# A change to a kernel

A Trainium2 kernel in raw Bass. Each change is traced through the code before it is run; then its result is given, and at the end why.

## The inputs

From the reference program:

~~~python
kernel_name = 'mk_decoder_postln_d2_seqx_r8_a44d4e'
~~~

The reference program's inputs, by name, type and shape:

~~~text
x: float32 [32, 128, 128]
ctx_1024: float32 [32, 128, 128]
mask_BxS2_bk0: bool [32, 128]
mask_Bx1xSxS2_ik1: int32 [32, 1, 128, 128]
L0_attn_Wk: float32 [128, 128]
L0_attn_Wv: float32 [128, 128]
L0_attn_Wr: float32 [128, 128]
L0_attn_Wo: float32 [128, 128]
L0_attn_spatial_decay: float32 [128]
L0_attn_spatial_first: float32 [128]
L0_attn_mix_k: float32 [128]
L0_attn_mix_v: float32 [128]
L0_attn_mix_r: float32 [128]
L0_xattn_sa_wq: float32 [128, 1024]
L0_xattn_sa_wk: float32 [128, 1024]
L0_xattn_sa_wv: float32 [128, 1024]
L0_xattn_sa_wo: float32 [1024, 128]
L0_xattn_sa_bo: float32 [128]
L0_xattn_ca_wq: float32 [128, 1024]
L0_xattn_ca_wk: float32 [128, 1024]
L0_xattn_ca_wv: float32 [128, 1024]
L0_xattn_ca_wo: float32 [1024, 128]
L0_xattn_ca_bo: float32 [128]
L0_xattn_ln1_g: float32 [128]
L0_xattn_ln1_b: float32 [128]
L0_xattn_ln2_g: float32 [128]
L0_xattn_ln2_b: float32 [128]
L0_xattn_ln3_g: float32 [128]
L0_xattn_ln3_b: float32 [128]
L0_xattn_fc1_w: float32 [128, 512]
L0_xattn_fc1_b: float32 [512]
L0_xattn_fc2_w: float32 [512, 128]
L0_xattn_fc2_b: float32 [128]
L0_ffn_norm_weight: float32 [128]
L0_ffn_gate_w: float32 [8, 128]
L0_ffn_w1: float32 [8, 256, 128]
L0_ffn_b1: float32 [8, 256]
L0_ffn_w2: float32 [8, 128, 256]
L0_ffn_b2: float32 [8, 128]
L1_attn_Wq: float32 [128, 128]
L1_attn_bq: float32 [128]
L1_attn_Wk: float32 [128, 128]
L1_attn_bk: float32 [128]
L1_attn_Wv: float32 [128, 128]
L1_attn_bv: float32 [128]
L1_attn_Wo: float32 [128, 128]
L1_attn_bo: float32 [128]
L1_xattn_Wq: float32 [128, 128]
L1_xattn_bq: float32 [128]
L1_xattn_Wk: float32 [128, 128]
L1_xattn_bk: float32 [128]
L1_xattn_Wv: float32 [128, 128]
L1_xattn_bv: float32 [128]
L1_xattn_Wo: float32 [128, 128]
L1_ffn_gate_w: float32 [8, 128]
L1_ffn_w1: float32 [8, 128, 448]
L1_ffn_w2: float32 [8, 448, 128]
L1_ffn_w3: float32 [8, 128, 448]
~~~

## The kernel

This version passes the check below. Parts that the changes do not touch are left out, as marked.

~~~python
from contextlib import ExitStack
import concourse.bass as bass
from concourse import mybir
F32 = mybir.dt.float32
BF16 = mybir.dt.bfloat16
ALU = mybir.AluOpType
ACT = mybir.ActivationFunctionType
AX = mybir.AxisListType
B, T, D = 32, 128, 128
NB = 4
NIT = B // NB
W = NB * T
# ... lines 13 to 20 left out
FF = 512
E0, HID = 8, 256
E1, F1, CAP = 8, 448, int(T * 2 / 8 * 1.25)
# ... lines 24 to 35 left out
def build(nc, ins, out):
    ctx = ExitStack()
    with ctx:
        def sb(name, shape, dt=F32):
            return ctx.enter_context(nc.sbuf_tensor(name, shape, dt))
        def sem(name):
            return ctx.enter_context(nc.semaphore(name))
        bank = [ctx.enter_context(nc.psum_tensor(f"bank{i}", [128, BANK], F32)) for i in range(8)]
        X = sb("X", [128, B, D])
        C = sb("C", [128, B, D])
        H = sb("H", [128, B, D])
        X4 = X[:].rearrange("p (i b) d -> p i (b d)", b=NB)
        C4 = C[:].rearrange("p (i b) d -> p i (b d)", b=NB)
        H4 = H[:].rearrange("p (i b) d -> p i (b d)", b=NB)
        ident = sb("ident", [128, 128])
# ... lines 51 to 75 left out
        gate1 = sb("gate1", [128, E1])
# ... lines 77 to 81 left out
        wff = sb("wff", [128, 2 * FF + 2 * E0 * HID])
        fc1 = wff[:, 0:FF]
        fc2 = wff[:, FF:2 * FF].rearrange("p (t m) -> p t m", m=D)
        w1_l0 = wff[:, 2 * FF:2 * FF + E0 * HID].rearrange("p (e f) -> p e f", e=E0)
        w2_l0 = wff[:, 2 * FF + E0 * HID:].rearrange("p (e t m) -> p e t m", e=E0, m=D)
# ... lines 87 to 105 left out
        loaded = {k: sem("loaded_" + k) for k in ("ident", "consts", "x_first", "x", "rwkv", "mix", "ctx", "small", "attention", "ff", "mask", "rows",
# ... lines 107 to 110 left out
        class rk:
            xT = sem("rk_xT")
# ... lines 113 to 121 left out
        class rp:
            mixed = sem("rp_mixed")
            v_sb = sem("rp_v_sb")
            num = sem("rp_num")
            den = sem("rp_den")
            normed = sem("rp_normed")
        class at:
# ... lines 129 to 134 left out
            v_sb = sem("at_v_sb")
# ... lines 136 to 148 left out
            normed = sem("at_normed")
            gained = sem("at_gained")
            affine = sem("at_affine")
        class ff:
# ... lines 153 to 161 left out
            normed = sem("ff_normed")
# ... lines 163 to 165 left out
        class g0:
            stats = sem("g0_stats")
            rstd = sem("g0_rstd")
            tokens = sem("g0_tokens")
            tT = sem("g0_tT")
            tT_sb = sem("g0_tT_sb")
            logits = sem("g0_logits")
# ... lines 173 to 187 left out
        class l1:
# ... lines 189 to 206 left out
            v_sb = sem("l1_v_sb")
# ... lines 208 to 211 left out
            normed = sem("l1_normed")
        class lx:
            mask_in_even = sem("lx_mask_in_even")
            mask_in_odd = sem("lx_mask_in_odd")
            mask_f = sem("lx_mask_f")
            turned = sem("lx_turned")
            turned_sb = sem("lx_turned_sb")
            vq = sem("lx_vq")
            q_sb = sem("lx_q_sb")
            k = sem("lx_k")
            k_sb = sem("lx_k_sb")
            v_sb = sem("lx_v_sb")
            scores = sem("lx_scores")
            silu = sem("lx_silu")
            masked = sem("lx_masked")
            pv = sem("lx_pv")
            heads_sb = sem("lx_heads_sb")
            out_ready = sem("lx_out_ready")
            res_sum = sem("lx_res_sum")
            stats = sem("lx_stats")
            normed = sem("lx_normed")
# ... lines 233 to 239 stand in the diff
            chosen = sem("g1_chosen")
            counts = sem("g1_counts")
        class m1:
            zeroed = sem("m1_zeroed")
            onehot = sem("m1_onehot")
            combine = sem("m1_combine")
            disp = sem("m1_disp")
            combT = sem("m1_combT")
            up = sem("m1_up")
            silu = sem("m1_silu")
            hidden = sem("m1_hidden")
            down = sem("m1_down")
            down_sb = sem("m1_down_sb")
            outT = sem("m1_outT")
            y = sem("m1_y")
            six_read = sem("m1_six_read")
            seven_read = sem("m1_seven_read")
            stats = sem("m1_stats")
            rstd = sem("m1_rstd")
            normed = sem("m1_normed")
# ... lines 260 to 262 left out
        def need(eng, s, count):
            if count > 0:
                eng.wait_ge(s, count)
# ... lines 266 to 295 left out
        def idle_passes(n, o):
            for _ in range(n):
                nc.tensor.transpose(o[:, 0:T], ident[:], ident[:])
        def rwkv_pe(pe):
            def turn(g):
                for b in range(NB):
                    last = nc.tensor.transpose(bank[7 * g][:, b * T:(b + 1) * T], X[:, NB * g + b, :], ident[:])
                last.then_inc(rk.xT, 1)
# ... lines 304 to 331 left out
        def rwkv_act(act):
            for g in range(AHEAD):
                act.wait_ge(rk.xT, g + 1)
                src = bank[7 * g][:, :].rearrange("p (b t) -> p b t", b=NB)
                nc.scalar.activation(flat(rk_xT[g]), bank[7 * g][:, :], ACT.Copy)
                nc.scalar.activation(rk_xx[g][0:32, :, 1:T], src[0:32, :, 0:T - 1], ACT.Copy)
                nc.scalar.activation(rk_xx[g][32:64, :, 0:T - 1], src[32:64, :, 1:T], ACT.Copy)
                nc.scalar.activation(rk_xx[g][64:128], src[64:128], ACT.Copy).then_inc(rk.shift_sb, 1)
# ... lines 340 to 345 left out
        def rwkv_dve(dve):
# ... lines 347 to 377 left out
            def normal(g):
                dve.wait_ge(rk.rstd, g + 1)
                for b in range(NB):
                    nc.vector.tensor_scalar(X[:, NB * g + b, :], rk_res[g][:, b, :], rk_mv[g][:, b, 0:1],
# ... lines 382 to 461 left out
        def attention_pe(pe):
# ... lines 463 to 465 left out
            def project(step, place, u, piece):
                (wq, wk, _, _), xT, cT = values(u)
                o = ring(step, place)
                for j in range(4):
                    t = 4 * (piece % 2) + j
                    w, src = ((wq, xT), (wk, cT))[piece // 2]
# ... lines 472 to 478 left out
            def turn(step, place, u, g):
                need(pe, at.scaled, 4 * u + g + 1)
                o = ring(step, place)
                for h in range(GH):
                    last = nc.tensor.transpose(o[:, h * T:(h + 1) * T], at_probs[:, g, h, :], ident[:])
                last.then_inc(at.probsT, 1)
            def weigh(step, place, u, half):
                need(pe, at.probsT_sb, 4 * u + 2 * half + 2)
                need(pe, at.v_sb, 2 * u + half + 1)
# ... lines 488 to 510 left out
            def turn_tokens(step, place, u):
# ... lines 512 to 515 left out
                else:
                    need(pe, rp.normed, b // TWO - FIRST_PAIR + 1)
                last = nc.tensor.transpose(o[:, 0:T], (X, H)[a][:, b, :], ident[:])
                if a == 1:
                    last = nc.tensor.transpose(o[:, T:2 * T], C[:, b, :], ident[:])
# ... lines 521 to 528 left out
            def pair_tokens(i, o):
                for b in range(TWO):
                    last = nc.tensor.transpose(o[:, b * T:(b + 1) * T], X[:, TWO * (FIRST_PAIR + i) + b, :], ident[:])
                last.then_inc(rk.xT, 1)
# ... lines 533 to 546 left out
            def hidden_in(g, o):
                pe.wait_ge(at.affine, order[1, NB * g + NB - 1] + 1)
                for b in range(NB):
                    last = nc.tensor.transpose(o[:, b * T:(b + 1) * T], H[:, NB * g + b, :], ident[:])
# ... lines 551 to 561 left out
            def tokens_in(o):
                pe.wait_ge(g0.tokens, 1)
                for b in range(NB):
                    last = nc.tensor.transpose(o[:, b * T:(b + 1) * T], g0_t[:, b, :], ident[:])
                last.then_inc(g0.tT, 1)
            def logits(o):
                pe.wait_ge(g0.tT_sb, 1)
                for b in range(NB):
                    last = nc.tensor.matmul(o[:, b * E0:(b + 1) * E0], g0_tT[0][:, b * T:(b + 1) * T],
                                            gate0[:, :], start=True, stop=True)
                last.then_inc(g0.logits, 1)
            def shares_in(o):
                pe.wait_ge(g0.combine, 1)
                for b in range(NB):
                    last = nc.tensor.transpose(o[:, b * T:(b + 1) * T], combine0[0][:, b, :], ident[:])
                last.then_inc(g0.cT, 1)
            def early(u, o):
# ... lines 579 to 589 left out
                if u == LOGITS_AT:
                    logits(o)
# ... lines 592 to 606 left out
            def pair_read(step):
                for after, read, counted in ((0, rk.shift_sb, AHEAD), (1, rk.exps, AHEAD), (2, rp.v_sb, 0), (7, rk.res_sum, AHEAD)):
# ... lines 609 to 611 left out
            for u in range(-2, UNITS + 1):
                now, nxt, old, far = 0 <= u < UNITS, 0 <= u + 1 < UNITS, 0 <= u - 1, u + 2 < UNITS
                if old:
# ... lines 615 to 617 left out
                    need(pe, at.v_sb, 2 * min(u, UNITS - 1) + 2)
# ... lines 619 to 629 left out
                if nxt:
                    need(pe, at.xT_sb, min(u + 2, UNITS))
                    need(pe, at.v_sb, 2 * u + 1)
# ... lines 633 to 636 left out
                    if u == 0:
                        need(pe, at.v_sb, 2)
# ... lines 639 to 668 left out
                if u >= 0:
                    need(pe, at.v_sb, 2 * min(u + 1, UNITS - 1) + 1)
# ... lines 671 to 675 left out
        def attention_act(act):
# ... lines 677 to 683 left out
            def project(step, place, u, piece):
# ... lines 685 to 688 left out
                nc.scalar.activation(dst.rearrange("p t n -> p (t n)"), ring(step, place)[:, :], ACT.Copy,
                                     scale=DH0 ** -0.5 if piece < 2 else 1.0).then_inc(at.qk_sb, 1)
            def turned(step, place, u, g):
                act.wait_ge(at.probsT, 4 * u + g + 1)
                need(act, at.pv, 2 * u)
                nc.scalar.activation(at_probsT[:, g, :, :].rearrange("p h t -> p (h t)"), ring(step, place)[:, :],
                                     ACT.Copy).then_inc(at.probsT_sb, 1)
            def pair_shift(i, src):
                act.wait_ge(rk.xT, AHEAD + i + 1)
                act.wait_ge(rk.v, AHEAD + i)
                src = src[:, 0:TWO * T].rearrange("p (b t) -> p b t", b=TWO)
                nc.scalar.activation(rp_xT, src, ACT.Copy)
                nc.scalar.activation(rp_xx[0:32, :, 1:T], src[0:32, :, 0:T - 1], ACT.Copy)
                nc.scalar.activation(rp_xx[32:64, :, 0:T - 1], src[32:64, :, 1:T], ACT.Copy)
                nc.scalar.activation(rp_xx[64:128], src[64:128], ACT.Copy).then_inc(rk.shift_sb, 1)
# ... lines 704 to 710 left out
            def pair_v(i, src):
                act.wait_ge(rk.v, AHEAD + i + 1)
                need(act, rp.num, i)
                nc.scalar.activation(flat(rp_v), src[:, 0:TWO * T], ACT.Copy).then_inc(rp.v_sb, 1)
            for u in range(-2, UNITS + 1):
# ... lines 716 to 734 left out
                if far:
                    n = 1 + unit(u + 2)[0]
                    act.wait_ge(at.xT_ready, u + 3)
                    nc.scalar.activation(at_xT[u % 2][:, 0:n, :].rearrange("p a t -> p (a t)"),
                                         ring(u, 13)[:, 0:n * T], ACT.Copy).then_inc(at.xT_sb, 1)
# ... lines 740 to 744 left out
                for g in range(2):
                    if u == HIDDEN_AT[g]:
                        act.wait_ge(ff.hT, g + 1)
                        nc.scalar.activation(ff_xT[g], o[:, :], ACT.Copy).then_inc(ff.hT_sb, 1)
# ... lines 749 to 753 left out
                if u == TOKENS_AT:
                    act.wait_ge(g0.tT, 1)
                    nc.scalar.activation(g0_tT[0], o[:, :], ACT.Copy).then_inc(g0.tT_sb, 1)
# ... lines 757 to 759 left out
                if u == SHARES_AT:
                    act.wait_ge(g0.cT, 1)
                    nc.scalar.activation(m0_cT, o[:, :], ACT.Copy).then_inc(g0.cT_sb, 1)
        def attention_dve(dve):
# ... lines 764 to 768 left out
            def greatest(u, g):
                dve.wait_ge(at.scores, 2 * u + g // 2 + 1)
                nc.vector.tensor_reduce(at_nmax[:, g, :], bank[g][:, :].rearrange("p (h t) -> p h t", h=GH),
                                        AX.X, ALU.max, negate=True).then_inc(at.maxes, 1)
# ... lines 773 to 785 left out
            def value(step, place, u, j):
                dve.wait_ge(at.v_ready, 2 * u + j + 1)
                nc.vector.tensor_copy(at_v[u % 2][:, j * 512:(j + 1) * 512], ring(step, place)[:, :])\
                    .then_inc(at.v_sb, 1)
            tt = nc.vector.tensor_tensor
            def pair_early(u):
                i = pair_at(u, 3)
                if i is not None:
                    dve.wait_ge(rk.exps, AHEAD + i + 1)
                    dve.wait_ge(rp.v_sb, i + 1)
# ... lines 796 to 837 left out
            def pair_late(u):
                i = pair_at(u, 9)
                if i is not None:
                    dve.wait_ge(rk.rstd, AHEAD + i + 1)
                    for b in range(TWO):
                        last = nc.vector.tensor_scalar(X[:, TWO * (FIRST_PAIR + i) + b, :], rp_res[:, b, :],
                                                       rp_mv[:, b, 0:1], rp_rstd[:, b:b + 1], ALU.subtract, ALU.mult)
                    last.then_inc(rp.normed, 1)
            def pair_residual(u):
                i = pair_at(u, 7)
                if i is not None:
                    dve.wait_ge(rk.y, AHEAD + i + 1)
                    b = TWO * (FIRST_PAIR + i)
                    tt(flat(rp_res), ring(u, 14)[:, 0:TWO * D], X[:, b:b + TWO, :].rearrange("p b d -> p (b d)"), ALU.add)\
# ... lines 852 to 905 left out
            for u in range(-2, UNITS + 1):
# ... lines 907 to 944 left out
                if old:
                    dve.wait_ge(at.rstd, u)
                    need(dve, at.gained, u - 2)
                    nc.vector.tensor_scalar(at_nrm[s], at_res[s], at_mv[s][:, 0:1], at_rstd[s][:, 0:1],
                                            ALU.subtract, ALU.mult).then_inc(at.normed, 1)
# ... lines 950 to 953 left out
        def attention_pool(pool):
            def biased(u):
# ... lines 956 to 959 left out
                else:
                    need(pool, rp.normed, b // TWO - FIRST_PAIR + 1)
                nc.gpsimd.tensor_tensor(at_xb[u % 2], (X, H)[a][:, b, :], rows[("sa_bo", "ca_bo")[a]][:, :], ALU.add)\
# ... lines 963 to 970 left out
            for u in range(UNITS):
# ... lines 972 to 989 left out
                pool.wait_ge(at.normed, u + 1)
# ... lines 991 to 1017 left out
        def top_two(dve, logits, best, eq, hot, top, rest, ranks=(0, 1)):
            nb = logits.shape[1]
# ... lines 1020 to 1022 left out
            for k in ranks:
                src = rest if k else logits
                nc.vector.tensor_reduce(best[:, k, :], src, AX.X, ALU.max)
# ... lines 1026 to 1030 left out
                nc.vector.tensor_reduce(top, eq, AX.X, ALU.max)
# ... lines 1032 to 1049 left out
        ff_xT = [r.take(W), None]
        ff_h = [[r.take(W) for _ in range(NFF)], None]
# ... lines 1052 to 1063 left out
        ff_h[1] = [r.take(W)]
        g0_tT = [r.take(W), None]
# ... lines 1066 to 1070 left out
        ff_xT[1] = r.take(W)
        ff_h[1] += [r.take(W) for _ in range(NFF - 1)]
# ... lines 1073 to 1075 left out
        m0_cT = r.take(W)
        m0_h = [r.take(NH0, W) for _ in range(2)]
        m0_res = [r.take(NB, D) for _ in range(2)]
        g0_tT[1] = r.take(W)
        combine0 = [wbig[:, 0:W].rearrange("p (b t) -> p b t", b=NB), r.take(NB, 128)]
        assert r.at <= RECURRENCE + 2 * 2 * T + 4 * NT0 * T
        EXPERTS = NIT * E0
# ... lines 1083 to 1100 left out
        def tail0_pe(pe):
            def hidden_in(g):
# ... lines 1103 to 1106 left out
                for b in range(NB):
                    last = nc.tensor.transpose(bank[6][:, b * T:(b + 1) * T], H[:, NB * g + b, :], ident[:])
# ... lines 1109 to 1124 left out
            def tokens_in(g):
                pe.wait_ge(g0.tokens, g + 1)
                pe.wait_ge(ff.gelu, NFF * (min(g + 1, NIT - 1) + 1))
                for b in range(NB):
                    last = nc.tensor.transpose(bank[6][:, b * T:(b + 1) * T], g0_t[:, b, :], ident[:])
                last.then_inc(g0.tT, 1)
            def logits(g):
                pe.wait_ge(g0.tT_sb, g + 1)
                pe.wait_ge(ff.res_sum, min(g + 1, NIT - 1) + 1)
                for b in range(NB):
                    last = nc.tensor.matmul(bank[7][:, b * E0:(b + 1) * E0], g0_tT[g % 2][:, b * T:(b + 1) * T],
                                            gate0[:, :], start=True, stop=True)
                last.then_inc(g0.logits, 1)
            def shares_in(g):
                pe.wait_ge(g0.combine, g + 1)
                for b in range(NB):
                    last = nc.tensor.transpose(bank[6][:, b * T:(b + 1) * T], combine0[g % 2][:, b, :], ident[:])
# ... lines 1142 to 1166 left out
            for n in range(NIT):
                first, second = n + 2 < NIT, 0 <= n + 1 < NIT
                for e in range(E0):
# ... lines 1170 to 1188 left out
                    if second and e == 4:
                        logits(n + 1)
# ... lines 1191 to 1194 left out
        def tail0_act(act):
            def hidden_in(g):
                act.wait_ge(ff.hT, g + 1)
                need(act, ff.up, NFF * (g - 1))
                nc.scalar.activation(ff_xT[g % 2], bank[6][:, :], ACT.Copy).then_inc(ff.hT_sb, 1)
# ... lines 1200 to 1204 left out
            def tokens_in(g):
                act.wait_ge(g0.tT, g + 1)
                need(act, m0.up, E0 * NH0 * (g - 1))
                nc.scalar.activation(g0_tT[g % 2], bank[6][:, :], ACT.Copy).then_inc(g0.tT_sb, 1)
# ... lines 1209 to 1211 left out
            def shares_in(g):
                act.wait_ge(g0.cT, g + 1)
                need(act, m0.bias, g)
                nc.scalar.activation(m0_cT, bank[6][:, :], ACT.Copy).then_inc(g0.cT_sb, 1)
# ... lines 1216 to 1221 left out
            for n in range(NIT):
                first, second = n + 2 < NIT, 0 <= n + 1 < NIT
# ... lines 1224 to 1244 left out
        def ff_normal(dve, g):
            dve.wait_ge(ff.rstd, g + 1)
            scaled(ff_site, ff_res, ff_res).then_inc(ff.normed, 1)
# ... lines 1248 to 1257 left out
        def route_tokens(dve, g):
            dve.wait_ge(g0.rstd, g + 1)
            need(dve, g0.tT, g)
            for b in range(NB):
                last = nc.vector.scalar_tensor_tensor(g0_t[:, b, :], X[:, NB * g + b, :], g0_site.rstd[:, b:b + 1],
                                                      rows["norm_w"][:, :], ALU.mult, ALU.mult)
            last.then_inc(g0.tokens, 1)
        def route_logits(dve, g, o):
            dve.wait_ge(g0.logits, g + 1)
# ... lines 1267 to 1285 left out
        def tail0_dve(dve):
# ... lines 1287 to 1318 left out
            for n in range(NIT + 1):
                first, second, now = n + 2 < NIT, 0 <= n + 1 < NIT, 0 <= n < NIT
# ... lines 1321 to 1367 left out
        def ff_affine(pool, g):
            pool.wait_ge(ff.normed, g + 1)
# ... lines 1370 to 1372 left out
        def tail0_pool(pool):
            for n in range(-1, NIT + 1):
                first, g = n + 2 < NIT, n + 2
# ... lines 1376 to 1428 left out
        def attn1_pe(pe):
            def tables():
                pe.wait_ge(l1.tables, 1)
                for k in range(4):
                    nc.tensor.transpose(bank[4][:, k * T:(k + 1) * T], l1_plain[:, k, :], ident[:])
                for k in range(2):
                    last = nc.tensor.transpose(bank[5][:, k * T:(k + 1) * T], l1_turn[:, k, :], ident[:])
                last.then_inc(l1.tables_ready, 1)
            def tokens(t):
                need(pe, l1.v_sb, min(t, B - 1) + 1)
                need(pe, l1.res_sum, t - 1)
                need(pe, l1.xT_sb, min(t + 3, B))
                nc.tensor.transpose(bank[7][:, 0:T], X[:, t + 3, :], ident[:]).then_inc(l1.turned, 1)
            def project(b):
                xT = l1_xT[b % 3]
                pe.wait_ge(l1.xT_sb, b + 1)
                need(pe, l1.turned_halves, b)
                for k, w in enumerate((w_l1[:, 0:D], l1_wturned[:, 0, :], w_l1[:, D:2 * D], l1_wturned[:, 1, :])):
                    last = nc.tensor.matmul(bank[6][:, k * T:(k + 1) * T], w, xT, start=True, stop=True)
# ... lines 1448 to 1457 left out
            def turn(b, g):
                pe.wait_ge(l1.probs, QUAD * b + g + 1)
                turned1(pe, b - (g < 2), (g - 2) % 4)
                for h in range(QUAD):
                    last = nc.tensor.transpose(ring1(b, g)[:, h * T:(h + 1) * T], l1_probs[b % 2][:, g, h, :], ident[:])
                last.then_inc(l1.probsT, 1)
            def weigh(b):
# ... lines 1465 to 1467 left out
                pe.wait_ge(l1.v_sb, min(b + 2, B))
# ... lines 1469 to 1490 left out
            for t in range(-3, B + 2):
# ... lines 1492 to 1499 left out
                if t + 3 < B:
                    tokens(t)
# ... lines 1502 to 1508 left out
        def attn1_act(act):
# ... lines 1510 to 1516 left out
            def turned(b, g):
                act.wait_ge(l1.probsT, QUAD * b + g + 1)
                need(act, l1.pv, b - 1)
                nc.scalar.activation(l1_probsT[b % 2][:, g, :, :].rearrange("p h t -> p (h t)"), ring1(b, g)[:, :],
                                     ACT.Copy).then_inc(l1.probsT_act, 1)
            def tokens(t):
                act.wait_ge(l1.turned, t + 4)
                nc.scalar.activation(l1_xT[(t + 3) % 3], bank[7][:, 0:T], ACT.Copy).then_inc(l1.xT_sb, 1)
            for t in range(-3, B + 1):
# ... lines 1526 to 1531 left out
                if t + 3 < B:
                    tokens(t)
# ... lines 1534 to 1538 left out
        def attn1_dve(dve):
            def greatest(b, g):
                dve.wait_ge(l1.scores, b + 1)
                nc.vector.tensor_reduce(l1_nmax[b % 2][:, g, :], bank[g][:, :].rearrange("p (h t) -> p h t", h=QUAD),
                                        AX.X, ALU.max, negate=True).then_inc(l1.maxes, 1)
# ... lines 1544 to 1562 left out
            def values(b):
# ... lines 1564 to 1567 left out
                nc.vector.tensor_tensor(l1_spots[b % 3], src, bias, ALU.add).then_inc(l1.v_sb, 1)
            def residual(b):
# ... lines 1570 to 1572 left out
                need(dve, l1.normed, b - 1)
# ... lines 1574 to 1592 left out
            nc.vector.tensor_reduce(l1_slot, headmask[:, :].rearrange("p (i s) -> p s i", s=QUAD), AX.X, ALU.max)
# ... lines 1594 to 1626 left out
        def attn1_pool(pool):
            def biased(b):
                need(pool, l1.res_sum, b - 1)
                nc.gpsimd.tensor_tensor(l1_xb[b % 2], X[:, b, :], rows["l1_bo"][:, :], ALU.add).then_inc(l1.xb_sb, 1)
# ... lines 1631 to 1638 left out
            def inv(b):
# ... lines 1640 to 1644 left out
                nc.gpsimd.tensor_scalar(X[:, b, :], l1_res[b % 2], l1_mv[b % 2][:, 0:1], l1_rstd[b % 2][:, 0:1],
                                        ALU.subtract, ALU.mult).then_inc(l1.normed, 1)
# ... lines 1647 to 1649 left out
                if 0 <= t + 2 < B:
                    keys(t + 2)
                if 0 <= t < B:
                    biased(t)
            pool.drain()
        r = Room()
        QUADS = 4
        lx_xcm = [r.take(3, T) for _ in range(4)]
        lx_mi = [r.take(NB, T).bitcast(mybir.dt.int32) for _ in range(2)]
        lx_mf = [r.take(NB, T) for _ in range(2)]
        lx_q = [r.take(QUADS, T) for _ in range(2)]
        lx_k = [r.take(T) for _ in range(2)]
        lx_v = [r.take(QUADS, D) for _ in range(4)]
        lx_w = [r.take(QUADS, QUADS, T) for _ in range(2)]
        lx_headsT = r.take(D)
        lx_res = [r.take(D) for _ in range(2)]
        lx_stats = r.take(6)
        lx_mv = [r.take(2) for _ in range(2)]
        lx_var = r.take(1)
        lx_rstd = [r.take(1) for _ in range(2)]
# ... lines 1670 to 1675 stand in the diff
                need(pe, lx.turned_sb, b)
                for k, src in enumerate((X[:, b, :], C[:, b, :], lx_mf[(b // NB) % 2][:, b % NB, :])):
                    last = nc.tensor.transpose(bank[4][:, k * T:(k + 1) * T], src, ident[:])
                last.then_inc(lx.turned, 1)
            def project(b):
                xT, cT = lx_xcm[b % 4][:, 0, :], lx_xcm[b % 4][:, 1, :]
                pe.wait_ge(lx.turned_sb, b + 1)
                need(pe, lx.q_sb, b)
                need(pe, lx.v_sb, b)
                nc.tensor.matmul(bank[5][:, 0:D], cT, w_l1x[:, 2, :], start=True, stop=True)
                nc.tensor.matmul(bank[5][:, D:D + T], w_l1x[:, 0, :], xT, start=True, stop=True).then_inc(lx.vq, 1)
            def key(b):
                pe.wait_ge(lx.turned_sb, b + 1)
                need(pe, lx.heads_sb, b - 2)
                need(pe, lx.k_sb, b)
                nc.tensor.matmul(bank[7][:, T:2 * T], w_l1x[:, 1, :], lx_xcm[b % 4][:, 1, :], start=True, stop=True)\
                    .then_inc(lx.k, 1)
            def score(b):
                pe.wait_ge(lx.q_sb, b + 1)
                pe.wait_ge(lx.k_sb, b + 1)
# ... lines 1696 to 1698 left out
                    last = nc.tensor.matmul(bank[i][:, :], lx_k[b % 2][p:p + 32, :],
                                            lx_q[b % 2][p:p + 32, :, :].rearrange("p s t -> p (s t)"),
                                            start=True, stop=True)
                last.then_inc(lx.scores, 1)
            def weigh(b):
                pe.wait_ge(lx.masked, QUADS * (b + 1))
                pe.wait_ge(lx.v_sb, b + 1)
                need(pe, lx.heads_sb, b)
                need(pe, lx.k_sb, min(b + 3, B))
                for s in range(QUADS):
                    for j in range(QUADS):
                        last = nc.tensor.matmul(bank[7][32 * j:32 * j + 32, 0:T], lx_v[b % 4][:, s, 32 * j:32 * j + 32],
                                                lx_w[b % 2][:, j, s, :], start=(s == 0), stop=(s == QUADS - 1),
                                                skip_group_check=True)
                last.then_inc(lx.pv, 1)
            def output(b):
                pe.wait_ge(lx.heads_sb, b + 1)
                need(pe, lx.res_sum, b)
                nc.tensor.matmul(bank[6][:, 0:D], lx_headsT, w_l1x[:, 3, :], start=True, stop=True)\
                    .then_inc(lx.out_ready, 1)
# ... lines 1719 to 1726 stand in the diff
                    score(t + 1)
                if t >= 1:
                    output(t - 1)
                if 0 <= t + 2 < B:
                    key(t + 2)
        def attnx_act(act):
            def keys(b):
                act.wait_ge(lx.k, b + 1)
                need(act, lx.scores, b - 1)
                nc.scalar.activation(lx_k[b % 2], bank[7][:, T:2 * T], ACT.Identity, bias=cols["l1x_bk"][:, 0:1])\
                    .then_inc(lx.k_sb, 1)
            def silu(b, i):
                act.wait_ge(lx.scores, b + 1)
                need(act, lx.pv, b - 1)
                nc.scalar.activation(lx_w[b % 2][:, i, :, :].rearrange("p s t -> p (s t)"), bank[i][:, :], ACT.Silu,
                                     scale=DH1 ** -0.5).then_inc(lx.silu, 1)
            def heads(b):
                act.wait_ge(lx.pv, b + 1)
                need(act, lx.out_ready, b)
                nc.scalar.activation(lx_headsT, bank[7][:, 0:T], ACT.Copy).then_inc(lx.heads_sb, 1)
            def turned(b):
                act.wait_ge(lx.turned, b + 1)
                need(act, lx.masked, QUADS * (b - 3))
                nc.scalar.activation(lx_xcm[b % 4].rearrange("p k t -> p (k t)"), bank[4][:, 0:3 * T], ACT.Copy)\
                    .then_inc(lx.turned_sb, 1)
            for t in range(-3, B + 1):
                now = 0 <= t < B
                if now:
                    for i in range(QUADS):
                        silu(t, i)
                if t >= 1:
# ... lines 1758 to 1763 stand in the diff
            def values(b):
                dve.wait_ge(lx.vq, b + 1)
                need(dve, lx.pv, b - 3)
                src, bias = (ap.rearrange("p (j s d) -> p s j d", j=QUADS, s=QUADS)
                             for ap in (bank[5][:, 0:D], rows["l1x_bv"][:, :]))
                nc.vector.tensor_tensor(lx_spots[b % 4], src, bias, ALU.add).then_inc(lx.v_sb, 1)
            def queries(b):
                dve.wait_ge(lx.vq, b + 1)
                need(dve, lx.scores, b - 1)
                nc.vector.scalar_tensor_tensor(lx_q[b % 2], bank[5][:, D:D + T].unsqueeze(1).to_broadcast([128, QUADS, T]),
                                               cols["l1x_bq"][:, 0:1],
                                               lx_slot[:, :].unsqueeze(2).to_broadcast([128, QUADS, T]),
                                               ALU.add, ALU.mult).then_inc(lx.q_sb, 1)
            def mask(b, i):
                dve.wait_ge(lx.silu, QUADS * b + i + 1)
                w = lx_w[b % 2][:, i, :, :]
                nc.vector.tensor_tensor(w, w, lx_xcm[b % 4][:, 2, :].unsqueeze(1).to_broadcast([128, QUADS, T]),
                                        ALU.mult).then_inc(lx.masked, 1)
            def residual(b):
                dve.wait_ge(lx.out_ready, b + 1)
                need(dve, lx.normed, b - 1)
                nc.vector.tensor_tensor(lx_res[b % 2], bank[6][:, 0:D], X[:, b, :], ALU.add).then_inc(lx.res_sum, 1)
# ... lines 1786 to 1789 left out
            nc.vector.tensor_reduce(lx_slot, headmask[:, :].rearrange("p (i s) -> p s i", s=QUADS), AX.X, ALU.max)
# ... lines 1791 to 1803 left out
        def attnx_pool(pool):
# ... lines 1805 to 1810 left out
            for b in range(B):
                if b % NB == 2 and b // NB + 2 < NIT:
# ... lines 1813 to 1818 left out
                nc.gpsimd.tensor_scalar(X[:, b, :], lx_res[b % 2], lx_mv[b % 2][:, 0:1], lx_rstd[b % 2][:, 0:1],
                                        ALU.subtract, ALU.mult).then_inc(lx.normed, 1)
        def attnx_sp(sp, mask_dram):
            for n in range(NIT):
# ... lines 1823 to 1825 left out
        g1_shifted = r.take(B, E1)
        g1_best = r.take(2, B)
        g1_eq = r.take(B, E1)
        g1_hot = [r.take(B, E1) for _ in range(2)]
        g1_top = r.take(B)
        g1_rest = r.take(B, E1)
        g1_max = r.take(B)
        g1_sum = r.take(B)
        g1_chosen = r.take(B * E1 // 2).bitcast(BF16)
        probs1 = r.take(B, E1)
        place1 = r.take(B, E1)
        m1_hot = [r.take(E1, CAP) for _ in range(2)]
        m1_comb = [r.take(ECP) for _ in range(2)]
        m1_disp = [r.take(E1, NB1, CAP) for _ in range(2)]
        m1_combT = [r.take(NB1, 3, T), None]
        m1_s = [wff[:, NB1 * ECP + k * SLOTS:NB1 * ECP + (k + 1) * SLOTS] for k in range(3)]
        m1_h = [r.take(FT1, SLOTS) for _ in range(2)]
        m1_out = [r.take(3, D) for _ in range(2)]
        m1_site = [site(), site()]
        flatC = C[:].rearrange("p b d -> p (b d)")
# ... lines 1846 to 1852 stand in the diff
        def tile_at(k, t):
            return k * FT1 + t
        def spots(k, t):
            u = 7 * k + 2 * t
            return bank[u % 5], bank[(u + 1) % 5]
        def overwritten(k, t):
            u = 7 * k + 2 * t + (1 if t < PAIRS else 0) - 5
            return tile_at(u // 7, u % 7 // 2) + 1 if u >= 0 else 0
        def into(b):
            return b + NB1 * max(0, b // NB1 - 1)
        def outof(b):
            return b + NB1 * min(b // NB1 + 2, NIT1)
        def hot_in(b):
            return b if b < NB1 else b + NB1
# ... lines 1867 to 1884 stand in the diff
                nc.tensor.matmul(bank[6][:, 0:EC], X[:, b, :], m1_hot[b % 2].rearrange("p e c -> p (e c)"),
                                 start=True, stop=True).then_inc(m1.disp, 1)
            def spread_(b):
                pe.wait_ge(m1.combine, b + 1)
                need(pe, m1.seven_read, into(b))
                for c in range(NCH):
                    last = nc.tensor.transpose(bank[7][0:CROWS, c * T:(c + 1) * T],
                                               m1_comb[b % 2][:, c * CROWS:(c + 1) * CROWS], ident[:])
                last.then_inc(m1.combT, 1)
            def up(n, e, t):
                k = n * E1 + e
                if e == 0 and t == 0:
                    pe.wait_ge(m1.six_read, into(NB1 * n + NB1 - 1) + 1)
                need(pe, m1.hidden, overwritten(k, t))
                x = m1_disp[n % 2][:, e, :, :].rearrange("p b c -> p (b c)")
                first, second = spots(k, t)
                if t < PAIRS:
                    f = 128 * t
                    nc.tensor.matmul(first[:, 0:SLOTS], w13_l1[:, e, f:f + 128], x, start=True, stop=True)
                    f = F1 + REST + 128 * t
# ... lines 1905 to 1908 left out
                    nc.tensor.matmul(first[:, 0:SLOTS], w13_l1[:, e, f:f + 2 * REST], x, start=True, stop=True)\
                        .then_inc(m1.up, 1)
            def down(k):
                pe.wait_ge(m1.hidden, tile_at(k, FT1 - 1) + 1)
                need(pe, m1.down_sb, k)
                for t in range(FT1):
                    last = nc.tensor.matmul(bank[5][:, 0:SLOTS], w2_l1[:, k % E1, t, :], m1_h[k % 2][:, t, :],
                                            start=(t == 0), stop=(t == FT1 - 1))
                last.then_inc(m1.down, 1)
            def turn(b, o, behind):
                pe.wait_ge(m1.down_sb, E1 * (b // NB1 + 1))
                need(pe, m1.six_read, outof(b) - behind)
                src = m1_outT[(b // NB1) % 2][:, b % NB1, :]
                for c in range(NCH):
                    last = nc.tensor.transpose(o[0:CROWS, c * D:(c + 1) * D], src[:, c * CROWS:(c + 1) * CROWS], ident[:])
                last.then_inc(m1.outT, 1)
            def gather(b, o, behind):
                pe.wait_ge(m1.six_read, outof(b) + 1)
                need(pe, m1.seven_read, outof(b) - behind)
                for c in range(NCH):
# ... lines 1929 to 1940 stand in the diff
                .then_inc(g1.counts, 1)
            for b in range(NB1):
                dispatch(b)
                idle_passes(12, bank[7])
            pe.wait_ge(m1.zeroed, 1)
            for n in range(NIT1):
                for e in range(E1):
                    for t in range(FT1):
                        at_ = tile_at(e, t)
                        up(n, e, t)
                        b = at_ - TURN_AT
                        if n == 0 and 0 <= b < NB1:
                            spread_(b)
                        if n >= 1 and 0 <= b < NB1:
                            turn(NB1 * (n - 1) + b, bank[6], 0)
                        if n >= 1 and 0 <= b - 1 < NB1:
                            gather(NB1 * (n - 1) + b - 1, bank[7], 0)
                        b, other = (at_ - SPREAD_AT) // 2, (at_ - SPREAD_AT) % 2
                        if n < LAST and 0 <= b < NB1:
                            if other:
                                spread_(NB1 * (n + 1) + b)
                            else:
                                dispatch(NB1 * (n + 1) + b)
                        if t == 1 and n * E1 + e >= 1:
                            down(n * E1 + e - 1)
            down(NIT1 * E1 - 1)
            for b in range(NB1 + 1):
                if b < NB1:
                    turn(NB1 * LAST + b, (bank[6], bank[0], bank[1])[b % 3], 2)
# ... lines 1970 to 1978 stand in the diff
                                     bank[6][:, 0:EC].rearrange("p (e c) -> p e c", e=E1), ACT.Copy)\
                    .then_inc(m1.six_read, 1)
            def silu(k, t):
                u = tile_at(k, t)
                act.wait_ge(m1.up, u + 1)
                need(act, m1.hidden, u - 2)
                o, i = (0, 128) if t < PAIRS else (128 - REST, REST)
                nc.scalar.activation(m1_s[u % 3][o:128, :], spots(k, t)[0][0:i, 0:SLOTS], ACT.Silu).then_inc(m1.silu, 1)
            def lowered(k):
                act.wait_ge(m1.down, k + 1)
                e = k % E1
                nc.scalar.activation(m1_outT[(k // E1) % 2][:, :, e * CAP:(e + 1) * CAP],
                                     bank[5][:, 0:SLOTS].rearrange("p (b c) -> p b c", b=NB1), ACT.Copy)\
                    .then_inc(m1.down_sb, 1)
            def turned(b, src):
                act.wait_ge(m1.outT, b + 1)
# ... lines 1995 to 2002 stand in the diff
                dispatched(b)
            for n in range(NIT1):
                for e in range(E1):
                    for t in range(FT1):
                        at_ = tile_at(e, t)
                        silu(n * E1 + e, t)
                        b = at_ - TURN_AT
                        if n >= 1 and 0 <= b < NB1:
                            turned(NB1 * (n - 1) + b, bank[6])
                        b, other = (at_ - SPREAD_AT) // 2, (at_ - SPREAD_AT) % 2
                        if n < LAST and 0 <= b < NB1 and not other:
                            dispatched(NB1 * (n + 1) + b)
                        if t == 1 and n * E1 + e >= 1:
                            lowered(n * E1 + e - 1)
            lowered(NIT1 * E1 - 1)
# ... lines 2018 to 2031 stand in the diff
                dve.wait_ge(g1.exps, 1)
                nc.vector.tensor_reduce(g1_sum, probs1, AX.X, ALU.add)
                dve.drain()
                nc.vector.reciprocal(g1_sum, g1_sum)
                dve.drain()
                nc.vector.tensor_tensor(probs1, probs1, spread(g1_sum), ALU.mult)
                dve.drain()
                top_two(dve, probs1, g1_best, g1_eq, g1_hot, g1_top, g1_rest)
                nc.vector.tensor_tensor(g1_eq, g1_hot[0], g1_hot[1], ALU.add)
                dve.drain()
                nc.vector.tensor_copy(g1_chosen, g1_eq.rearrange("p b e -> p (b e)")).then_inc(g1.chosen, 1)
                dve.wait_ge(g1.counts, 1)
                nc.vector.tensor_tensor(place1.rearrange("p b e -> p (b e)"), bank[5][:, 0:B * E1],
                                        g1_eq.rearrange("p b e -> p (b e)"), ALU.mult)
                dve.drain()
            def onehot(b):
                nc.vector.tensor_tensor(m1_hot[b % 2], place1[:, b, :].unsqueeze(2).to_broadcast([128, E1, CAP]),
                                        slot[:, :].unsqueeze(1).to_broadcast([128, E1, CAP]), ALU.is_equal)\
                    .then_inc(m1.onehot, 1)
            def spread_(b):
                dve.wait_ge(m1.combT, b + 1)
                nc.vector.tensor_copy(m1_combT[(b // NB1) % 2][0:CROWS, b % NB1, :, :].rearrange("p c t -> p (c t)"),
                                      bank[7][0:CROWS, 0:NCH * T]).then_inc(m1.seven_read, 1)
            def hidden(k, t):
                u = tile_at(k, t)
                dve.wait_ge(m1.silu, u + 1)
                if t == 0:
                    need(dve, m1.down, k - 1)
                first, second = spots(k, t)
                p, gate = (0, second) if t < PAIRS else (128 - REST, first)
                nc.vector.tensor_tensor(m1_h[k % 2][p:128, t, :], m1_s[u % 3][p:128, :], gate[p:128, 0:SLOTS], ALU.mult)\
                    .then_inc(m1.hidden, 1)
            def residual(b, src):
                dve.wait_ge(m1.y, b + 1)
                nc.vector.tensor_tensor(m1_res[:, b % NB1, :], src[:, 0:D], X[:, b, :], ALU.add)\
                    .then_inc(m1.seven_read, 1)
            def stats_(j):
                h = NB * (j % 2)
                dve.drain()
                measure(dve, m1_site[j % 2], m1_res[:, h:h + NB, :]).then_inc(m1.stats, 1)
            def normal(j):
# ... lines 2073 to 2080 stand in the diff
                last = nc.vector.memset(m1_h[k][0:128 - REST, PAIRS, :], 0.0)
            last.then_inc(m1.zeroed, 1)
            for b in range(NB1):
                need(dve, m1.disp, b - 1)
                onehot(b)
            for n in range(NIT1):
                for e in range(E1):
                    for t in range(FT1):
                        at_ = tile_at(e, t)
                        b = at_
                        if n == 0 and 0 <= b < NB1:
                            if b < 2:
                                dve.wait_ge(m1.disp, NB1 - 1 + b)
                            else:
                                dve.wait_ge(m1.combine, b - 1)
                            onehot(b)
                        hidden(n * E1 + e, t)
                        b = at_ - TURN_AT
                        if n == 0 and 0 <= b < NB1:
                            spread_(b)
                        if n >= 1 and 0 <= b - 1 < NB1:
# ... lines 2102 to 2144 left out
        def tail1_sp(sp, out_v):
            for j in range(2 * NIT1):
                sp.wait_ge(m1.normed, j + 1)
                sp.dma_start(out_v[j], X[:, NB * j:NB * j + NB, :]).then_inc(stored, 16)
# ... lines 2149 to 2154 left out
        def _(sp):
# ... lines 2156 to 2159 left out
            load(ident[:, :], ins["c_ident"], "ident")
            first = AHEAD * NB
            load(X[:, 0:first, :], x_v[:, 0:first, :], "x_first")
# ... lines 2163 to 2168 left out
            load(X[:, first:B, :], x_v[:, first:B, :], "x")
# ... lines 2170 to 2198 left out
            load(gate1[:, :], ins["gate1"], "small")
# ... lines 2200 to 2259 left out
        def _(pe):
            pe.wait_ge(loaded["ident"], 16)
# ... lines 2262 to 2279 left out
        def _(act):
# ... lines 2281 to 2283 left out
            nc.scalar.activation(rk_u, cols["first"][:, :], ACT.Copy, scale=1.0 / T)
# ... lines 2285 to 2329 left out
def kernel(**inputs):
# ... lines 2331 to 2337 left out
    arrays = {
# ... lines 2339 to 2354 left out
        "gate1": t("L1_ffn_gate_w"), "moe1_w1": a["L1_ffn_w1"], "moe1_w3": a["L1_ffn_w3"], "moe1_w2": a["L1_ffn_w2"],
# ... lines 2356 to 2381 left out
~~~

## The check

Each version is built for the chip and then run in the instruction-level simulator with its race detector on. The run must end, and the outputs must be finite and agree with the reference within bounds. A version can fail by a data race, a semaphore race, a deadlock, NaN or inf, wrong values, a read of memory that it has not written, or a refusal by the build. The simulator fills memory that was never written with NaN and refuses most reads of bytes that still belong to an earlier tile.

## Change 1, to the kernel above

~~~diff
--- before.py
+++ after.py
@@ -233,7 +233,6 @@
         class g1:
             xT = sem("g1_xT")
             xT_act = sem("g1_xT_act")
-            xT_dve = sem("g1_xT_dve")
             logits = sem("g1_logits")
             shifted = sem("g1_shifted")
             exps = sem("g1_exps")
@@ -1670,6 +1669,21 @@
         lx_slot = r.take(QUADS)
         lx_spots = [bass.AP(v.tensor, v.offset, [v.ap[0], [D + DH1, QUADS], [QUADS * DH1, QUADS], [1, DH1]])
                     for v in lx_v]
+        ROUTED_AFTER = 3
+        def routed_tokens(pe, b):
+            pe.wait_ge(lx.normed, b + 1)
+            pe.wait_ge(lx.turned_sb, min(b + 2 * ROUTED_AFTER, B))
+            need(pe, g1.xT_act, b)
+            nc.tensor.transpose(bank[4][:, 3 * T:4 * T], X[:, b, :], ident[:]).then_inc(g1.xT, 1)
+        def routed_logits(pe, b):
+            pe.wait_ge(g1.xT_act, b + 1)
+            pe.wait_ge(lx.q_sb, min(b + 2 * ROUTED_AFTER, B))
+            pe.wait_ge(lx.v_sb, min(b + 2 * ROUTED_AFTER, B))
+            nc.tensor.matmul(bank[5][:, D + T + b * E1:D + T + (b + 1) * E1], g1_xT[:, b, :], gate1[:, :],
+                             start=True, stop=True).then_inc(g1.logits, 1)
+        def routed_copy(act, b):
+            act.wait_ge(g1.xT, b + 1)
+            nc.scalar.activation(g1_xT[:, b, :], bank[4][:, 3 * T:4 * T], ACT.Copy).then_inc(g1.xT_act, 1)
         def attnx_pe(pe):
             def turn(b):
                 pe.wait_ge(lx.mask_f, b // NB + 1)
@@ -1719,8 +1733,12 @@
             for t in range(-3, B + 1):
                 if t >= 1:
                     weigh(t - 1)
+                if t > ROUTED_AFTER:
+                    routed_logits(pe, t - ROUTED_AFTER - 1)
                 if 0 <= t + 2 < B:
                     project(t + 2)
+                if t >= ROUTED_AFTER:
+                    routed_tokens(pe, t - ROUTED_AFTER)
                 if t + 3 < B:
                     turn(t + 3)
                 if 0 <= t + 1 < B:
@@ -1758,6 +1776,8 @@
                     heads(t - 1)
                 if t + 3 < B:
                     turned(t + 3)
+                if t >= ROUTED_AFTER:
+                    routed_copy(act, t - ROUTED_AFTER)
                 if 0 <= t + 2 < B:
                     keys(t + 2)
         def attnx_dve(dve):
@@ -1846,7 +1866,7 @@
         m1_res = C[:, 0:NB1, :]
         m1_combT[1] = flatC[:, NB1 * D:NB1 * D + NB1 * 3 * T].rearrange("p (b c t) -> p b c t", b=NB1, c=3)
         m1_outT = [wff[:, 0:NB1 * ECP].rearrange("p (b c) -> p b c", b=NB1), r.take(NB1, ECP)]
-        g1_xT = [wff[:, c * W:(c + 1) * W] for c in range(NIT)]
+        g1_xT = wff[:, 0:B * T].rearrange("p (b t) -> p b t", b=B)
         TILES = FT1 * E1 * NIT1
         TURN_AT, SPREAD_AT = 2, 14
         LAST = NIT1 - 1
@@ -1867,18 +1887,6 @@
         def hot_comb(b):
             return b + NB1
         def tail1_pe(pe):
-            def tokens(c):
-                need(pe, (g1.xT_act, g1.xT_dve)[c % 2], (c - 4) // 2 + 1)
-                for b in range(NB):
-                    last = nc.tensor.transpose(bank[c % 4][:, b * T:(b + 1) * T], X[:, NB * c + b, :], ident[:])
-                last.then_inc(g1.xT, 1)
-            def logits(c):
-                pe.wait_ge((g1.xT_act, g1.xT_dve)[c % 2], c // 2 + 1)
-                for b in range(NB):
-                    k = NB * c + b
-                    last = nc.tensor.matmul(bank[4][:, k * E1:(k + 1) * E1], g1_xT[c][:, b * T:(b + 1) * T],
-                                            gate1[:, :], start=True, stop=True)
-                last.then_inc(g1.logits, 1)
             def dispatch(b):
                 pe.wait_ge(m1.onehot, hot_in(b) + 1)
                 need(pe, m1.six_read, into(b))
@@ -1929,12 +1937,10 @@
                     last = nc.tensor.matmul(o[:, 0:D], m1_combT[(b // NB1) % 2][0:CROWS, b % NB1, c, :],
                                             m1_out[b % 2][0:CROWS, c, :], start=(c == 0), stop=(c == NCH - 1))
                 last.then_inc(m1.y, 1)
-            for c in range(NIT):
-                tokens(c)
-                if c >= 2:
-                    logits(c - 2)
-            logits(NIT - 2)
-            logits(NIT - 1)
+            routed_logits(pe, B - ROUTED_AFTER)
+            for b in range(B - ROUTED_AFTER + 1, B):
+                routed_tokens(pe, b)
+                routed_logits(pe, b)
             idle_passes(95, bank[7])
             pe.wait_ge(g1.chosen, 1)
             nc.tensor.matmul(bank[5][:, 0:B * E1], upper[:, :], g1_chosen[:, :], start=True, stop=True)\
@@ -1970,9 +1976,6 @@
                 if b >= 1:
                     gather(NB1 * LAST + b - 1, (bank[7], bank[2])[(b - 1) % 2], 1)
         def tail1_act(act):
-            def tokens(c):
-                act.wait_ge(g1.xT, c + 1)
-                nc.scalar.activation(g1_xT[c], bank[c % 4][:, :], ACT.Copy).then_inc(g1.xT_act, 1)
             def dispatched(b):
                 act.wait_ge(m1.disp, b + 1)
                 nc.scalar.activation(m1_disp[(b // NB1) % 2][:, :, b % NB1, :],
@@ -1995,8 +1998,8 @@
                 need(act, m1.y, b - 1)
                 nc.scalar.activation(m1_out[b % 2][0:CROWS, :, :].rearrange("p c d -> p (c d)"), src[0:CROWS, 0:NCH * D],
                                      ACT.Copy).then_inc(m1.six_read, 1)
-            for c in range(0, NIT, 2):
-                tokens(c)
+            for b in range(B - ROUTED_AFTER + 1, B):
+                routed_copy(act, b)
             act.wait_ge(g1.shifted, 1)
             nc.scalar.activation(probs1, g1_shifted, ACT.Exp).then_inc(g1.exps, 1)
             for b in range(NB1):
@@ -2018,14 +2021,11 @@
             for b in range(NB1):
                 turned(NB1 * LAST + b, (bank[6], bank[0], bank[1])[b % 3])
         def tail1_dve(dve):
-            def tokens(c):
-                dve.wait_ge(g1.xT, c + 1)
-                nc.vector.tensor_copy(g1_xT[c], bank[c % 4][:, :]).then_inc(g1.xT_dve, 1)
             def spread(ap):
                 return ap.unsqueeze(2).to_broadcast([128, B, E1])
             def route():
-                raw = bank[4][:, 0:B * E1].rearrange("p (b e) -> p b e", b=B)
-                dve.wait_ge(g1.logits, NIT)
+                raw = bank[5][:, D + T:D + T + B * E1].rearrange("p (b e) -> p b e", b=B)
+                dve.wait_ge(g1.logits, B)
                 nc.vector.tensor_reduce(g1_max, raw, AX.X, ALU.max)
                 dve.drain()
                 nc.vector.tensor_tensor(g1_shifted, raw, spread(g1_max), ALU.subtract).then_inc(g1.shifted, 1)
@@ -2073,8 +2073,6 @@
                 h = NB * (j % 2)
                 dve.wait_ge(m1.rstd, j + 1)
                 scaled(m1_site[j % 2], X[:, NB * j:NB * j + NB, :], m1_res[:, h:h + NB, :]).then_inc(m1.normed, 1)
-            for c in range(1, NIT, 2):
-                tokens(c)
             route()
             for k in range(2):
                 nc.vector.memset(m1_outT[k][:, :, EC:ECP], 0.0)
~~~

### Trace

1. The hunks, in order.
 - Semaphore `g1.xT_dve` is removed.
 - New `ROUTED_AFTER = 3`, `routed_tokens` (PE, bank 4 columns 384:512), `routed_logits` (PE, bank 5 from column D+T = 256) and `routed_copy` (ACT, bank 4 to `g1_xT`).
 - `attnx_pe` gets `routed_logits(t-4)` before `project(t+2)`, and `routed_tokens(t-3)` before `turn(t+3)`.
 - `attnx_act` gets `routed_copy(t-3)` between `turned(t+3)` and `keys(t+2)`.
 - `g1_xT` becomes one view of `wff[:, 0:4096]`, indexed by b.
 - `tail1_pe` loses its `tokens`/`logits` and finishes the last b values.
 - `tail1_act` and `tail1_dve` lose `tokens`; ACT copies the last b values.
 - `route` reads `raw` from bank 5 and waits for `g1.logits` >= B.

2. Removed names. `xT_dve` was used in the old PE `tokens`/`logits` and the DVE `tokens`; all of these go. The old waits on `g1.xT` in chunks of 4 go too. New counts: `g1.xT`, `g1.xT_act` and `g1.logits` each rise once per b, to 32, with one producing engine each. `dve.wait_ge(g1.logits, B)` therefore asks for 32, which is reached exactly once.

3. Coverage of b.
 - PE loop, t up to 32: `t >= 3` gives tokens 0..29; `t > 3` gives logits 0..28.
 - The tail does `routed_logits(pe, 29)`, then b = 30 and 31 with tokens and logits.
 - ACT loop: copies 0..29, then `range(30, 32)`.
 - Each b appears once and in order on both engines.

4. Shapes. The logits of b = 31 end at 256 + 32*8 = 512, exactly the bank's fp32 columns. The transposes use 384:512, while `turn` uses 0:384 and `turned` reads `0:3 * T`. `wff` has 1024 + 4096 = 5120 columns, so 4096 fit. The logits matmul takes 128x128 stationary and 128x8 moving, both SBUF fp32. The copy is ACT reading PSUM and writing SBUF, which is legal.

5. Does PE write bank 4 while ACT reads it?
 - At t = 3, b = 0, `routed_tokens` waits `turned_sb` >= 6. The last turn issued was `turn(5)` at t = 2, and its copy makes the count 6.
 - At t = 10, b = 7 asks for 13, with `turn(12)` the last issued.
 - At t = 32, b = 29 asks for min(35, 32).
 - `need(pe, g1.xT_act, b)` covers the previous routed copy.
 - PE then writes `turn(t+3)` into the same bank. Could ACT be reading the routed columns at that moment? On ACT, `turned(t+3)` comes first and waits `lx.turned` >= t+4, so `routed_copy(t-3)` cannot start until that turn has completed. The next PE write in bank 4 is `routed_tokens(t-2)`, behind `xT_act` >= t-2, which is the copy just discussed. For t >= 30 there is no `turn` to follow. No collision in bank 4.

6. Bank 5: DVE `values` and `queries` read columns 0:256 there, and the PSUM page of the Trainium skill says disjoint columns of one bank still collide across engines. At t = 4, b = 0 waits `q_sb` and `v_sb` >= 6; the last project issued was `project(5)`, so all six have been read. At t = 20, b = 16 asks 22 after `project(21)`. In the tail the bound is 32. The next DVE reads need `lx.vq` from `project(t+2)`, issued after the logits on PE, and the same skill page says matmuls complete in program order. DVE thus reads only after the logits landed. Closed.

7. Do the start flags spoil earlier logits? Each `project` matmul in bank 5 has `start=True`, which clears bits over the whole bank but not data. Every matmul in that bank is a single start-and-stop group, so no partial sum is open, and logits of earlier b values keep their data. In bank 4 only transposes write. The accumulating `weigh` is in bank 7 and is untouched.

8. Source data. `routed_tokens(b)` reads `X[:, b, :]` behind `lx.normed` >= b+1, the pool's final write of that slice. `residual(b)` precedes that write through the residual chain. The next write of X is `normal` in tail1, far later. `routed_logits` reads `g1_xT[:, b, :]` behind `xT_act` >= b+1. `gate1` is loaded under "small"; PE's wait for it is among omitted lines.

9. Is `wff` free during the cross attention? The printed holders are `fc1`, `fc2`, `w1_l0`, `w2_l0`, all of layer 0, plus `m1_outT[0]` and `m1_s` of tail1. The first copy waits for a PE transpose at t = 3, which follows all layer 0 matmuls on PE. Nothing printed in the attention phases reads `wff`, though lines 87 to 105 are left out and could place a view there. On the later side, the memset of `m1_outT[0]` comes after `route()`, which waits for all 32 logits, and the ACT `m1_s` writes come after `m1.up`. Ordered.

10. Can the new waits form a cycle?
 - PE at t waits in `routed_tokens(t-3)` for norm(t-3). `output(t-3)` was issued at t-2, and `output(t-2)` at t-1 already required `res_sum` >= t-2, so residual(t-3) is done.
 - The DVE stats step is in omitted lines. `residual(b)` needs `normed` >= b-1, so stats(t-3) must precede residual(t-1). Work in between, up to masks(t) and `values(t+2)`, uses scores issued at t-1 and `project(t+2)`, which stands before `routed_tokens` at t. No printed line makes it depend on a later PE instruction.
 - Pool's mask group step at b = 4n+2 concerns turns that PE issued by t = 4n, while norm(4n+2) is wanted only at t = 4n+5.
 - `routed_logits(t-4)` waits for ACT's copy in iteration t-1, which needs `routed_tokens(t-4)`, already issued. `keys(t+2)` sits behind `routed_copy(t-3)` on ACT, whose transpose precedes `key(t+2)` on PE.

11. Handover to tail1. After the last logits PE idles in bank 7, whose ACT readers are finished: `output(31)` waited `heads_sb` >= 32 and the scores waited for the keys. The counts matmul writes bank 5 columns 0:256 behind `g1.chosen`, which DVE raises after both reads of `raw`. `up` reuses banks 0 to 4: bank 4's last reader is copy 31, awaited by logits 31, and banks 0 to 3 were read by `silu`, passed by `masked` before the last `weigh`. DVE scratch written by `route` follows logits 31, hence norm 31 and the last pool read of `lx_res`.

12. Weighing. No failure appears in the printed lines. The riskiest new access is the logits write into bank 5 beside DVE's reads, closed by `pe.wait_ge(lx.q_sb, min(b + 2 * ROUTED_AFTER, B))` and its `v_sb` twin. What remains open is the omitted placement of views in `wff` and the DVE loop order. The forecast is that the version should pass.

Verdict before the run: it passes the check (chance of passing: 86 in 100).

### Result

The version passed the check. It also gave the right result on a Trainium2 chip.

## Why change 1 passed

A near version failed with a data race:

~~~text
PsumBankConflict: PSUM bank conflict (core 0): DVE READ(bank6) and the earlier PE WRITE(bank6) both use PSUM bank 6, partitions 0-31, and nothing orders them: the earlier instruction is PE instruction #8370 and engine DVE is only synchronized with PE instructions through #8369.
Prior Instruction I-14015 :  PE Matmult wait:S[lx_normed]>=1 out=[dt.float32@bank6_set+128:[[512, 128], [1, 128]]] in=[dt.float32@ident_set:[[128, 128], [1, 128]], dt.float32@X_set:[[4096, 128], [1, 128]]] start_tensor_calc=True stop_tensor_calc=True is_transpose=True tile_size=(128, 128) tile_position=(0, 0)  update:S[g1_xT]++1
[cut]
~~~

From that version to this one:

~~~diff
--- before.py
+++ after.py
@@ -1673,13 +1673,16 @@
         def routed_tokens(pe, b):
             pe.wait_ge(lx.normed, b + 1)
+            pe.wait_ge(lx.turned_sb, min(b + 2 * ROUTED_AFTER, B))
             need(pe, g1.xT_act, b)
-            nc.tensor.transpose(bank[6][:, D:D + T], X[:, b, :], ident[:]).then_inc(g1.xT, 1)
+            nc.tensor.transpose(bank[4][:, 3 * T:4 * T], X[:, b, :], ident[:]).then_inc(g1.xT, 1)
         def routed_logits(pe, b):
             pe.wait_ge(g1.xT_act, b + 1)
+            pe.wait_ge(lx.q_sb, min(b + 2 * ROUTED_AFTER, B))
+            pe.wait_ge(lx.v_sb, min(b + 2 * ROUTED_AFTER, B))
             nc.tensor.matmul(bank[5][:, D + T + b * E1:D + T + (b + 1) * E1], g1_xT[:, b, :], gate1[:, :],
                              start=True, stop=True).then_inc(g1.logits, 1)
         def routed_copy(act, b):
             act.wait_ge(g1.xT, b + 1)
-            nc.scalar.activation(g1_xT[:, b, :], bank[6][:, D:D + T], ACT.Copy).then_inc(g1.xT_act, 1)
+            nc.scalar.activation(g1_xT[:, b, :], bank[4][:, 3 * T:4 * T], ACT.Copy).then_inc(g1.xT_act, 1)
         def attnx_pe(pe):
             def turn(b):
@@ -1731,6 +1734,10 @@
                 if t >= 1:
                     weigh(t - 1)
+                if t > ROUTED_AFTER:
+                    routed_logits(pe, t - ROUTED_AFTER - 1)
                 if 0 <= t + 2 < B:
                     project(t + 2)
+                if t >= ROUTED_AFTER:
+                    routed_tokens(pe, t - ROUTED_AFTER)
                 if t + 3 < B:
                     turn(t + 3)
@@ -1739,8 +1746,4 @@
                 if t >= 1:
                     output(t - 1)
-                if t > ROUTED_AFTER:
-                    routed_logits(pe, t - ROUTED_AFTER - 1)
-                if t >= ROUTED_AFTER:
-                    routed_tokens(pe, t - ROUTED_AFTER)
                 if 0 <= t + 2 < B:
                     key(t + 2)
~~~

The weakest place is PSUM sharing. The Trainium skill's PSUM page says two engines on one bank and quadrant collide even at disjoint columns, and the message applies the same rule.

In the near version `routed_tokens` wrote bank 6 columns D:D+T after `output(t - 1)`, directly after it at t = 3 and with `routed_logits` between them from t = 4 on. DVE's `residual` reads `bank[6][:, 0:D]` once `lx.out_ready` is met, so it is ordered after `output` but not after the next transpose. The message says exactly this: DVE synchronized through #8369, transpose #8370 waiting `S[lx_normed]>=1`, which is b = 0 at t = 3. The DVE read is likely `residual(2)`; the printed part of the message names no DVE instruction.

Now the transpose is in bank 4, behind `pe.wait_ge(lx.turned_sb, min(b + 2 * ROUTED_AFTER, B))`: at t = 3 that is 6, the copy of `turn(5)`. It also stands before `turn(t + 3)`, and ACT's `turned` waits `lx.turned` for that turn, so its read follows both PE writes.

Bank 5 gets the same treatment. The `q_sb` and `v_sb` waits (6 at b = 0) let DVE finish with `project(5)`. The logits are issued before `project(t + 2)`, whose `lx.vq` releases DVE's next reads. The near version's bank 5 order, with logits after `project` and without these waits, does not appear in the printed part of the message, which concerns bank 6 at t = 3, before the first logits at t = 4.

The trace in hindsight. Steps 5 and 6 decided it: they test both shared banks against earlier and later readers, and their counts recompute (6, 13 and min(35, 32); 6 and 22). Step 5's remark on `t >= 30` holds, though `turn` already stops after t = 28; at t = 29 the `xT_act` wait still covers the copy. Steps 8, 9 and 10 rested partly on left-out lines: the "small" wait on PE, other views of `wff`, the DVE loop order and the Pool mask step. The pass shows that none of these broke this run.

To carry over. Disjoint columns order nothing.
